# A change to a kernel

A Trainium2 kernel in raw Bass. Each change is traced through the code before it is run; then its result is given, and at the end why.

## The inputs

The reference program's inputs, by name, type and shape:

~~~text
L0_attn_x: float32 [8, 512, 128]
L0_attn_w_qkv: float32 [384, 128]
L0_attn_w_out: float32 [128, 128]
L0_ffn_w1_w: float32 [512, 128]
L0_ffn_w1_s: float32 [512]
L0_ffn_w2_w: float32 [512, 128]
L0_ffn_w2_s: float32 [512]
L0_ffn_h1_w: float32 [512, 512]
L0_ffn_h1_s: float32 [512]
L0_ffn_h2_w: float32 [512, 512]
L0_ffn_h2_s: float32 [512]
L0_ffn_w3_w: float32 [128, 512]
L0_ffn_w3_s: float32 [128]
L1_attn_Wq: float32 [128, 1024]
L1_attn_Wk: float32 [128, 1024]
L1_attn_Wv: float32 [128, 1024]
L1_attn_W_pre_th: float32 [16, 16]
L1_attn_W_post_th: float32 [16, 16]
L1_attn_mem_k: float32 [16, 4, 64]
L1_attn_mem_v: float32 [16, 4, 64]
L1_attn_head_scale_params: float32 [1, 16, 1, 1]
L1_attn_Wg: float32 [128, 1024]
L1_attn_bg: float32 [1024]
L1_attn_Wo: float32 [1024, 128]
L1_ffn_gate_w: float32 [16, 128]
L1_ffn_w1: float32 [16, 64, 128]
L1_ffn_w3: float32 [16, 64, 128]
L1_ffn_w2: float32 [16, 128, 64]
L1_ffn_sw1: float32 [64, 128]
L1_ffn_sw3: float32 [64, 128]
L1_ffn_sw2: float32 [128, 64]
~~~

## The kernel

This version passes the check below. Parts that the changes do not touch are left out, as marked.

~~~python
from contextlib import ExitStack
from math import erf, exp, pi, sqrt
import numpy as np
import concourse.bass as bass
from concourse import mybir
F32 = mybir.dt.float32
BF16 = mybir.dt.bfloat16
ALU = mybir.AluOpType
ACT = mybir.ActivationFunctionType
X = mybir.AxisListType.X
P = 128
B, S, D = 8, 512, 128
TT = S // P
EPS = 1e-5
LOW = -1.0e30
LOWEST = -3.0e38
H0, HD0 = 16, 8
PAIRS = H0 // 2
SCALE0 = 1.0 / HD0 ** 0.5
SETS = 2
HS = H0 // SETS
SUM_COLS = 2 * HD0
V_COLS = 3 * SUM_COLS
Q_PARTS = (0, 0, 1, 1, 0, 2)
K_PARTS = (0, 1, 0, 1, 2, 0)
SLOTS = len(Q_PARTS)
MAX_ROW = SLOTS * HD0
STACK = MAX_ROW + 3
E_SLOTS = 3
HID0 = 512
KC = HID0 // P
H1, HD1, MEM, TOPK = 16, 64, 4, 64
NC = H1 * HD1 // P
J = MEM + S
QK_SCALE = 10.0
R8 = P // H1
SUBS = S // R8
PER_TILE = P // R8
GROUP = 4
RB = 64
PER_BLOCK = RB // R8
ROUNDS = TOPK // 8
TILE_ORDER = (3, 1, 0, 2)
SEQ = [PER_TILE * t + u for t in TILE_ORDER for u in range(PER_TILE)]
PAIR = 2
STEPS = SUBS // PAIR
STEPS_TILE, STEPS_BLOCK = PER_TILE // PAIR, PER_BLOCK // PAIR
SCORES_AT = {1: 0, 0: H1 * (MEM + P * 3), 2: 0, 3: 0}
SCORES_N = H1 * (MEM + P * 3) + H1 * (MEM + P)
MIX_SLOTS, X_SLOTS, E1_SLOTS, A_SLOTS = 4, 8, 4, 4
LIVE = 3
NARROW_FROM = 12
WINDOW = 16
AIM = TOPK - (WINDOW + 1) / 2
DAMP = (0.8, 0.6, 0.4)
COUNTS = len(DAMP)
EXPERTS, HID1, TOP_E = 16, 64, 4
MC = EXPERTS * HID1 // P
PAD_E = 8
def width(n):
    return MEM + GROUP * R8 * (n // GROUP + 1)
def narrow(n):
    return n >= NARROW_FROM
def ahead(s):
    out = [("vx", s)] if s <= TT else []
    for o in range(TT):
        t, at = TILE_ORDER[o], STEPS_TILE * (o - 1)
        if s == STEPS_TILE * o + STEPS_TILE // 2 + 1:
            out.append(("g", t))
        per, begin = (3, at) if o > 1 else (8, at + STEPS_TILE - 3)
        if o and s >= begin:
            out += [("qk", t, g) for g in range(H1) if g // per == s - begin]
    return out
def opening(full):
    out = []
    for g in range(H1):
        if g % 2 == 0 and not full:
            k = g // 2
            out += [("keys", 0), ("keys", 1), ("qnorm",)] if k == 0 else [("keys", k + 1)] if k + 1 < NC else []
        out.append(("qk", TILE_ORDER[0], g))
    return out
def pieces(w):
    return [(0, w)] if w <= 512 else [(0, w // 2), (w // 2, w - w // 2)]
class Ring:
    def __init__(self, keys):
        self.order = {k: n for n, k in enumerate(keys)}
        assert len(self.order) == len(keys)
    def bank(self, key):
        return self.order[key] % 2
    def nth(self, key):
        return self.order[key] + 1
def weight_layout():
    sizes = dict(wq=P, wqs=P, wk=P, wks=P, wv=P, wo0=SETS * P, w1s=KC, w2s=KC, h1s=KC, h2s=KC, w3s=P,
                 Wk=H1 * HD1, Wq=H1 * HD1, Wv=H1 * HD1, Wg=H1 * HD1, bg=NC, hs=P, Wo=NC * P, memk=NC * MEM,
                 pre=P, post=P, gate=EXPERTS)
    const = dict(rope_c=S, rope_s=S, ident=P, heads=P, sums=P, pick=2 * H1 - 2, first=SUBS, slope=SUBS, rank=WINDOW)
    return sizes, const
def columns(sizes):
    at, out = 0, {}
    for k, n in sizes.items():
        out[k] = (at, at + n)
        at += n
    return out, at
def network(nc, xT_d, x_d, w_d, c_d, cb_d, memv_d, ffn1_d, ffn2_d, moe_d, parts_d, maxes_d, out_d):
    W_AT, W_N = columns(weight_layout()[0])
    C_AT, C_N = columns(weight_layout()[1])
    F1_AT, F1_N = columns(dict(w1=HID0, w2=HID0, h1=KC * HID0))
    F2_AT, F2_N = columns(dict(h2=KC * HID0, w3=KC * P))
    M_AT, M_N = columns(dict(w1=MC * P + HID1, w3=MC * P + HID1, w2=(MC + 1) * P, spread=MC * P))
    with ExitStack() as ctx:
        def sb(name, shape, dt=F32):
            return ctx.enter_context(nc.sbuf_tensor(name, shape, dt))
        def sem(name):
            s = ctx.enter_context(nc.semaphore(name))
            sems.append(s)
            return s
# ... lines 117 to 119 left out
        CB_N = 3 * P + GROUP * GROUP * R8
# ... lines 121 to 123 left out
        def w(name):
            a, b = W_AT[name]
            return wts[:, a:b]
        def c(name):
            a, b = C_AT[name]
            return cst[:, a:b]
        ident = c("ident")
        identb, mask_s, mask_t = cstb[:, 0:P], cstb[:, P:2 * P], cstb[:, 2 * P:3 * P]
        mix_mask = cstb[:, 3 * P:].rearrange("p (v j) -> p v j", v=GROUP)
        tokens = sb("tokens", [P, 3 * S])
# ... lines 134 to 146 left out
        dots = sb("dots", [P, SCORES_N])
        at2 = sb("at2", [P, TT * H1 * RB])
        tail = sb("tail", [MEM, H1, RB // 2])
        gate = sb("gate", [P, NC, P])
        mixin = sb("mixin", [P, MIX_SLOTS, J])
# ... lines 152 to 191 left out
        stacks = kT[:, 0:PAIRS * S].bitcast(BF16).rearrange("p (z a s) -> p z a s", z=2, a=PAIRS)
        q_stack, k_stack = stacks[:, 0], stacks[:, 1]
        rope_t = at2[:, 0:2 * S].rearrange("p (z s) -> p z s", z=2)
        rot = at2[:, 2 * S:4 * S].rearrange("p (z s) -> p z s", z=2)
        parts = at2[:, 4 * S:7 * S].bitcast(BF16).rearrange("p (z k s) -> p z k s", z=2, k=3)
        part_t = at2[:, 7 * S:8 * S]
        E_N = S + 3 * P + 2 * P + P
        E_OFF = [0, S, S + 3 * P, S + 5 * P]
        exps = vx[:, 0:E_SLOTS * E_N].rearrange("p (z n) -> p z n", z=E_SLOTS)
        v_pad = dots[:, F1_N:F1_N + TT * PAIRS * V_COLS].rearrange("p (k a n) -> p k a n", k=TT, a=PAIRS)
        sums_in = og[:, :, :].rearrange("p (g c) s -> p g (c s)", g=SETS)
        free = F1_N + TT * PAIRS * V_COLS
        out0 = dots[:, free:free + SETS * S].rearrange("p (g s) -> p g s", g=SETS)
        rec0 = dots[:, free + SETS * S:free + 3 * S]
        row_max = dots[:, free + 3 * S:free + 3 * S + TT * H0].rearrange("p (t h) -> p t h", t=TT)
        k_rows = at2[:, 0:TT * H1 * HD1].rearrange("p (t n) -> p t n", t=TT)
        k_squares = squares[:, 0:H1 * HD1].rearrange("p (h d) -> p h d", h=H1)
        k_norm = og[:, 0, 0:TT * H1].rearrange("p (t h) -> p t h", t=TT)
        q_norm = og[0:H1, NC // 2:].rearrange("h c s -> h (c s)")
        Q_SLOTS = 4
        def squares_of(k):
            z = k % Q_SLOTS
            return squares[:, S * (2 + z):S * (3 + z)] if z < 2 else gate[:, 4 * z - 8:4 * z - 4].rearrange("p c s -> p (c s)")
        max_parts = squares[0:HS, 0:SETS * 3 * S // 2].bitcast(BF16).rearrange("h (g k s) -> h g k s", g=SETS, k=3)
        neg_rows = squares[0:HS, SETS * 3 * S // 2:]
        neg_left = rec0[0:HS]
        def f1(name):
            a, b = F1_AT[name]
            return dots[:, a:b]
        def f2(name):
            a, b = F2_AT[name]
            return at2[:, a:b]
        silu0 = kT[:, 0:KC * S].rearrange("p (c s) -> p c s", c=KC)
        hid = qT[:, 0:KC * S].rearrange("p (c s) -> p c s", c=KC)
        gelu1 = kT[:, KC * S:2 * KC * S].rearrange("p (c s) -> p c s", c=KC)
        gelu2 = qT[:, KC * S:2 * KC * S].rearrange("p (c s) -> p c s", c=KC)
        def mw(name):
            a, b = M_AT[name]
            return dots[:, a:b]
        silu1 = qT[:, 0:2 * S].rearrange("p (z s) -> p z s", z=2)
        gated = qT[:, 2 * S:4 * S].rearrange("p (z s) -> p z s", z=2)
        acts = vx[:, 0:(MC + 1) * S].rearrange("p (c s) -> p c s", c=MC + 1)
        comb_T = qT[0:EXPERTS, 4 * S:5 * S]
        logit_m = sb("logit_m", [P, TT])
        def small(z, n):
            return dots[:, M_N + P * z:M_N + P * z + TT * n].rearrange("p (t e) -> p t e", t=TT)
        logits, comb, top_e, rest_e = small(0, EXPERTS), small(1, EXPERTS), small(2, 8), small(3, EXPERTS + PAD_E)
        gates_e = sb("gates_e", [P, TT, EXPERTS + PAD_E])
        sum_e = sb("sum_e", [P, TT])
        rec_e = sb("rec_e", [P, TT])
        banks_a = [ctx.enter_context(nc.psum_tensor(f"pa{i}", [P, 512], F32)) for i in range(2)]
        banks_o = [ctx.enter_context(nc.psum_tensor(f"po{i}", [P, 512], F32)) for i in range(2)]
        banks_m = [ctx.enter_context(nc.psum_tensor(f"pm{i}", [P, 512], F32)) for i in range(2)]
        banks_t = [ctx.enter_context(nc.psum_tensor(f"pt{i}", [P, 512], F32)) for i in range(2)]
        def scores_keys(full):
            def banks(what):
                return [what + (z,) for z in range(len(pieces(MEM + P * (what[1] + 1))) if what[0] == "qk" else 2)]
            a = [x for what in opening(full) if what[0] == "qk" and what[2] % 2 == 0 for x in banks(what)]
            o = [x for what in opening(full) if what[0] != "qk" or what[2] % 2 for x in (banks(what) if what[0] == "qk" else [what])]
            for s in range(STEPS + 3):
                for what in ahead(s):
                    a += banks(what)
                if s >= 3 and has_tail(s - 3):
                    a.append(("tail", s - 3))
            o += [x for r in range(S // RB) for x in [("av", r)] + ([("wo", r // 2)] if r % 2 else [])]
            m = [("mix", i, z) for i in range(SUBS) for z in range(len(pieces(width(SEQ[i]))))]
            return a, o, m, [("post", i) for i in range(SUBS)]
        def has_tail(s):
            return SEQ[PAIR * s] % PER_TILE >= PER_TILE - GROUP
        KEYS, KEYS_AGAIN = scores_keys(False), scores_keys(True)
        FRONT_A = (["v"] + [("st", h, k) for h in range(H0) for k in range(TT)] + ["x1T"]
                   + [("f1", k) for k in range(KC)] + [("h1", k) for k in range(KC)] + [("h2", k) for k in range(KC)] + ["x2T"]
                   + [("k", t, z) for t in range(TT) for z in range(2)] + [("q", k) for k in range(NC)] + ["qs"])
        S_FIRST = [(i, h) for i in range(TT) for h in range(HS)]
        S_SECOND = [(i, h) for i in range(TT) for h in range(HS, H0)]
        S_BESIDE = 6
        def after_product(t, k):
            n, i = (TT - 1) * (MC + 1), (MC + 1) * t + k
            return S_FIRST[len(S_FIRST) * i // n:len(S_FIRST) * (i + 1) // n]
        START_O = ["rq", "rqs", "rk", "rks"]
        FRONT_O = ([("s",) + k for k in S_SECOND] + [("mT", 1)]
                   + [("den", 0), ("den", 1), "y0"]
                   + [("f2", k) for k in range(KC)] + ["y1"])
        EXPERTS_A = ["x3T"] + [("m1", k) for k in range(MC + 1)] + ["y3"]
        EXPERTS_O = (["lg", "cT"] + [x for k in range(MC + 1) for x in [("m3", k)] + ([("cb", k)] if k < MC else [])]
                     + [("s",) + k for k in S_FIRST] + [("mT", 0)])
        RINGS = [Ring(FRONT_A + KEYS[0]), Ring(FRONT_O + KEYS[1] + ["bad"]), Ring(KEYS[2]), Ring(KEYS[3])]
        RINGS_AGAIN = [Ring(k) for k in KEYS_AGAIN]
        RING_START = Ring(START_O + [("s",) + k for k in S_FIRST] + [("mT", 0)])
        RINGS_EXPERTS = [Ring(EXPERTS_A), Ring(START_O + EXPERTS_O)]
        w_in = sem("w_in")
        init_done = sem("init_done")
        pre_done = sem("pre_done")
        x_in = sem("x_in")
        a_full, a_free = sem("a_full"), sem("a_free")
        o_full, o_free = sem("o_full"), sem("o_free")
        m_full, m_free = sem("m_full"), sem("m_free")
        t_full, t_free = sem("t_full"), sem("t_free")
        v_chain = sem("v_chain")
        g_chain = sem("g_chain")
        rot_done = sem("rot_done")
        parts_done = sem("parts_done")
        parts_out = sem("parts_out")
        stack_in = sem("stack_in")
        rows_done = sem("rows_done")
        rows_out = sem("rows_out")
        rows_in = sem("rows_in")
        av0_done = sem("av0_done")
        sums_done = sem("sums_done")
        out0_done = sem("out0_done")
        var_done = sem("var_done")
        rstd_done = sem("rstd_done")
        x1_done, x2_done, x3_done, x4_done = (sem(f"x{i}_done") for i in range(1, 5))
        ffn_in = sem("ffn_in")
        moe_in = sem("moe_in")
        k_summed = sem("k_summed")
        k_rooted = sem("k_rooted")
        k_normed = sem("k_normed")
        q_sq = sem("q_sq")
        q_summed = sem("q_summed")
        rq_done = sem("rq_done")
# ... lines 313 to 328 left out
            def __init__(self, eng, s):
                self.eng, self.sem, self.n = eng, s, 0
            def mark(self, ins):
                self.n += 1
                ins.then_inc(self.sem, 1)
                return self.n
            def after(self, n):
                self.eng.wait_ge(self.sem, n)
            def link(self, ins):
                self.after(self.mark(ins))
        with nc.Block() as block:
            @block.sync
            def _(sp):
                sp.dma_start(wts[:, :], w_d).then_inc(w_in, 16)
                sp.dma_start(cst[:, :], c_d).then_inc(w_in, 16)
                sp.dma_start(dots[:, 0:CB_N + 2 * P], cb_d).then_inc(w_in, 16)
                sp.dma_start(memv[:, :], memv_d).then_inc(w_in, 16)
            @block.gpsimd
            def _(pool):
                nc.gpsimd.memset(xe[:, 0:MEM], 0.0)
                nc.gpsimd.memset(powers[:, 0:TT], -0.5)
                nc.gpsimd.memset(powers[:, TT:TT + PAIR], 0.5)
                nc.gpsimd.memset(powers[:, TT + PAIR:], -1.0)
                nc.gpsimd.memset(gates_e[:, :, :], -1.0).then_inc(init_done, 1)
                pool.wait_ge(w_in, 64)
                nc.gpsimd.tensor_tensor(sq[:, 0, 0:NC * MEM], w("memk"), w("memk"), ALU.mult).then_inc(pre_done, 1)
            @block.tensor
            def _(pe):
                pe.wait_ge(w_in, 64)
                pe.wait_ge(pre_done, 1)
                nc.tensor.matmul(banks_a[0][:, 0:NC * MEM], c("heads"), sq[:, 0, 0:NC * MEM], start=True,
                                 stop=True).then_inc(a_full, 1)
            @block.scalar
            def _(act):
                act.wait_ge(a_full, 1)
                nc.scalar.activation(nr[:, 0, 0:NC * MEM], banks_a[0][:, 0:NC * MEM], ACT.Sqrt).then_inc(a_free, 1)
            @block.vector
            def _(dve):
# ... lines 367 to 374 left out
                n = nr[:, 0, 0:NC * MEM]
                chain.link(nc.vector.tensor_scalar(n, n, 1e-12, None, ALU.max))
                chain.link(nc.vector.reciprocal(n, n))
                chain.link(nc.vector.tensor_tensor(memk_n[:, :], w("memk"), n, ALU.mult))
        def clear_semaphores():
            engines = (nc.sync, nc.scalar, nc.vector, nc.gpsimd, nc.tensor)
            for i, s in enumerate(sems):
                engines[i % len(engines)].sem_clear(s)
            nc.all_engine_barrier()
        clear_semaphores()
        def empty_banks(pe, A, O):
            def a_bank(key):
                if A.nth(key) > 2:
                    pe.wait_ge(a_free, A.nth(key) - 2)
                return banks_a[A.bank(key)]
            def o_bank(key):
                if O.nth(key) > 2:
                    pe.wait_ge(o_free, O.nth(key) - 2)
                return banks_o[O.bank(key)]
            return a_bank, o_bank
        def turned(bank, src):
            for t in range(TT):
                ins = nc.tensor.transpose(bank[:, P * t:P * t + P], src[:, t, :], ident)
            ins.then_inc(a_full, 1)
        def inverse_root(pool, k):
            pool.wait_ge(var_done, k + 1)
            nc.gpsimd.tensor_tensor(rstd[:, :], var[:, :], powers[:, 0:TT], ALU.pow).then_inc(rstd_done, 1)
# ... lines 402 to 414 left out
        def rows(bank):
            return bank[:, :].rearrange("p (t d) -> p t d", t=TT)
        def pair_of(s):
            return [(z, PAIR * s + z, SEQ[PAIR * s + z]) for z in range(PAIR)]
        def last_piece(n):
            return len(pieces(width(n))) - 1
        SEARCHED = [s for s in range(STEPS) if narrow(SEQ[PAIR * s])]
        def searched(s, full):
            return not full and s in SEARCHED
        def scores_sync(sp, R):
            A, O, M, T = R
# ... lines 426 to 452 left out
            def first_threshold(s):
                q, p, n = SEARCHED.index(s), s % LIVE, SEQ[PAIR * s]
                pool.wait_ge(moments_done, q + 1)
                chain.link(nc.gpsimd.tensor_tensor(spread_[:, p], meanvar[:, p, :, 1], powers[:, TT:TT + PAIR], ALU.pow))
                nc.gpsimd.tensor_tensor(slope_[:, p], spread_[:, p], c("slope")[:, n:n + PAIR], ALU.mult)
                chain.link(nc.gpsimd.tensor_tensor(shift[:, p], spread_[:, p], c("first")[:, n:n + PAIR], ALU.mult))
                nc.gpsimd.tensor_tensor(thr[:, p], meanvar[:, p, :, 0], shift[:, p], ALU.add).then_inc(thr_ready, 1)
            def corrected(s, r):
                q, p, n = SEARCHED.index(s), s % LIVE, SEQ[PAIR * s]
                pool.wait_ge(counted[r], q + 1)
                chain.link(nc.gpsimd.tensor_scalar(shift[:, p], signs[:, p], 2 * AIM - width(n), DAMP[r], ALU.add, ALU.mult))
                chain.link(nc.gpsimd.tensor_tensor(shift[:, p], shift[:, p], slope_[:, p], ALU.mult))
                nc.gpsimd.tensor_tensor(thr[:, p], thr[:, p], shift[:, p], ALU.add).then_inc(thr_done[r], 1)
# ... lines 466 to 476 left out
        def scores_tensor(pe, R, full):
            A, O, M, T = R
            a_bank, o_bank = empty_banks(pe, A, O)
            def head(t, g, bank_of):
                at = HD1 * (g % 2)
                for z, (j0, jn) in enumerate(pieces(MEM + P * (t + 1))):
                    ins = nc.tensor.matmul(bank_of(("qk", t, g, z))[:, 0:jn], qT_v[at:at + HD1, g // 2, P * t:P * t + P],
                                           kT_v[at:at + HD1, g // 2, j0:j0 + jn], start=True, stop=True)
                    ins.then_inc(a_full if bank_of is a_bank else o_full, 1)
            def open_scores():
                for what in opening(full):
                    if what[0] == "keys":
                        k, bank = what[1], o_bank(what)
                        for t in range(TT):
                            ins = nc.tensor.transpose(bank[:, P * t:P * t + P], k_rows[:, t, P * k:P * k + P], ident)
                        ins.then_inc(o_full, 1)
                    elif what[0] == "qnorm":
                        pe.wait_ge(a_free, A.nth("qs"))
                        bank = o_bank(what)
                        for t in range(TT):
                            ins = nc.tensor.transpose(bank[:, H1 * t:H1 * t + H1], q_norm[:, P * t:P * t + P], ident[0:H1, 0:H1])
                        ins.then_inc(o_full, 1)
                    else:
                        if what[2] % 2 == 0 and not full:
# ... lines 501 to 525 left out
            def mix(m, n):
                pe.wait_ge(mix_in[m % MIX_SLOTS], 16 * (m // MIX_SLOTS + 1))
                for z, (j0, jn) in enumerate(pieces(width(n))):
                    last = z == last_piece(n)
                    if M.nth(("mix", m, z)) > 2:
                        pe.wait_ge(m_free, M.nth(("mix", m, z)) - 2)
                    bank = banks_m[M.bank(("mix", m, z))]
                    ins = nc.tensor.matmul(bank[:, 0:jn], pre_b[:, :], mixin[:, m % MIX_SLOTS, j0:j0 + jn], start=True, stop=not last)
                    if last:
                        ins = nc.tensor.matmul(bank[:, jn - GROUP * R8:jn], identb, mix_mask[:, n % GROUP], start=False, stop=True)
                    ins.then_inc(m_full, 1)
# ... lines 537 to 553 left out
            def values(r):
# ... lines 555 to 561 left out
                for h in range(H1):
# ... lines 563 to 566 left out
                    if odd:
                        ins = nc.tensor.matmul(bank[at:at + HD1, col + RB // 2:col + RB], vx_v[0:MEM, t + 1, HD1 * h:HD1 * h + HD1],
                                               tail[:, h, :], start=False, stop=True)
                ins.then_inc(o_full, 1)
            def project(o):
                pe.wait_ge(o_free, O.nth(("av", 2 * o + 1)))
                bank = o_bank(("wo", o))
                for k in range(NC):
                    ins = nc.tensor.matmul(bank[:, 0:P], og[:, k, :], w("Wo")[:, P * k:P * k + P], start=k == 0, stop=k == NC - 1)
                ins.then_inc(o_full, 1)
            open_scores()
            for s in range(-1, STEPS + STEPS_BLOCK + 2):
# ... lines 579 to 592 left out
        def scores_scalar(act, R, full):
            A, O, M, T = R
            def gates(t):
                o = TILE_ORDER.index(t)
                if o:
                    act.wait_ge(o_free, O.nth(("av", 2 * o - 1)))
                for z in range(2):
                    act.wait_ge(a_full, A.nth(("g", t, z)))
                    bank = banks_a[A.bank(("g", t, z))]
                    for k in range(NC // 2):
                        kk = NC // 2 * z + k
                        ins = nc.scalar.activation(gate[:, kk], bank[:, P * k:P * k + P], ACT.Tanh, scale=0.5, bias=w("bg")[:, kk:kk + 1])
                    ins.then_inc(a_free, 1)
            def values(k):
                rows = min(P, J - P * k)
                for z in range(2):
                    act.wait_ge(a_full, A.nth(("vx", k, z)))
                    nc.scalar.copy(vx_v[0:rows, k, 512 * z:512 * z + 512], banks_a[A.bank(("vx", k, z))][0:rows, :]).then_inc(a_free, 1)
            def head(t, g):
                o = TILE_ORDER.index(t)
                wt = MEM + P * (t + 1)
                if g == 0 and o:
                    for s in mix_in:
                        act.wait_ge(s, 16 * max(o - 1, 1) * PER_TILE // MIX_SLOTS)
                for z, (j0, jn) in enumerate(pieces(wt)):
                    key = ("qk", t, g, z)
                    act.wait_ge(a_full, A.nth(key))
                    at = SCORES_AT[t] + g * wt + j0
                    nc.scalar.activation(dots[:, at:at + jn], banks_a[A.bank(key)][:, 0:jn], ACT.Copy,
                                         scale=rq[:, t, g:g + 1]).then_inc(a_free, 1)
            def gates_and_heads(s):
                for what in ahead(s):
                    if what[0] == "g":
                        gates(what[1])
                    elif what[0] == "vx":
                        values(what[1])
                    else:
                        head(what[1], what[2])
            def mixed(s):
                if PAIR * s >= X_SLOTS:
                    act.wait_ge(summed, s + 1 - X_SLOTS // PAIR)
                for y, m, n in pair_of(s):
                    for z, (j0, jn) in enumerate(pieces(width(n))):
                        act.wait_ge(m_full, M.nth(("mix", m, z)))
                        nc.scalar.copy(xs[m % X_SLOTS][:, j0:j0 + jn], banks_m[M.bank(("mix", m, z))][:, 0:jn]).then_inc(m_free, 1)
            def count(s, r):
                q = SEARCHED.index(s)
                act.wait_ge(thr_done[r - 1] if r else thr_ready, q + 1)
                if r == 0 and PAIR * s >= E1_SLOTS:
                    act.wait_ge(summed, s + 1 - E1_SLOTS // PAIR)
                for z, m, n in pair_of(s):
                    ins = nc.scalar.activation(ex[m % E1_SLOTS][:, 0:width(n)], xs[m % X_SLOTS][:, 0:width(n)], ACT.Sign, scale=-1.0,
                                               bias=thr[:, s % LIVE, z:z + 1], accum_out=signs[:, s % LIVE, z:z + 1])
                ins.then_inc(counted[r], 1)
            def exponentials(s):
                act.wait_ge(negm_done, s + 1)
                if searched(s, full):
                    act.wait_ge(thr_done[-1], SEARCHED.index(s) + 1)
                elif PAIR * s >= E1_SLOTS:
                    act.wait_ge(summed, s + 1 - E1_SLOTS // PAIR)
                for z, m, n in pair_of(s):
                    nc.scalar.activation(ex[m % E1_SLOTS][:, 0:width(n)], xs[m % X_SLOTS][:, 0:width(n)], ACT.Exp,
                                         bias=negm[:, s % LIVE, z:z + 1]).then_inc(ex_done, 1)
            def posted(s):
                r = s // STEPS_BLOCK
                if s % STEPS_BLOCK == 0 and r:
                    act.wait_ge(o_full, O.nth(("av", r - 1)))
                for z, m, n in pair_of(s):
                    t, u = n // PER_TILE, n % PER_BLOCK
# ... lines 662 to 689 left out
        def scores_vector(dve, chain, R, full):
            A, O, M, T = R
            def maxima(s):
                p, search = s % LIVE, searched(s, full)
                for z, m, n in pair_of(s):
                    dve.wait_ge(m_free, M.nth(("mix", m, last_piece(n))))
                    found = chain.mark(nc.vector.max(out=top[:, p, z], in_=xs[m % X_SLOTS][:, 0:width(n)]))
                    if search:
                        seen = chain.mark(nc.vector.bn_stats(moments[:, p, z], xs[m % X_SLOTS][:, 0:width(n) - GROUP * R8:2]))
                chain.after(found)
                nc.vector.tensor_scalar(negm[:, p], top[:, p, :, 0], -1.0, None, ALU.mult).then_inc(negm_done, 1)
                if search:
                    chain.after(seen)
                    for z in range(PAIR):
                        ins = nc.vector.bn_aggr(meanvar[:, p, z], moments[:, p, z])
                    ins.then_inc(moments_done, 1)
            def in_turn(s):
# ... lines 707 to 710 left out
                for _ in range(ROUNDS - 1):
# ... lines 712 to 716 left out
                    for z in range(PAIR):
                        chain.after(done[z])
                        done[z] = chain.mark(nc.vector.max(out=t8[z], in_=src[z]))
                chain.after(done[-1])
                return [best[:, z, 7:8] for z in range(PAIR)]
            def near_threshold(s):
# ... lines 723 to 732 left out
                for k in range(WINDOW // 8):
                    for z in range(PAIR):
                        chain.after(done[z])
                        done[z] = chain.mark(nc.vector.max(out=best[:, z, 8 * k:8 * k + 8], in_=left[z][:, 0:wn]))
                    if k < WINDOW // 8 - 1:
                        for z in range(PAIR):
# ... lines 739 to 767 left out
            def gated_rows(r):
                o, odd = divmod(r, 2)
                dve.wait_ge(o_full, O.nth(("av", r)))
                dve.wait_ge(a_free, A.nth(("g", TILE_ORDER[o], 1)))
                bank = banks_o[O.bank(("av", r))]
                nc.vector.scalar_tensor_tensor(out=og[:, :, RB * odd:RB * odd + RB], in0=gate[:, :, RB * odd:RB * odd + RB], scalar=1.0,
                                               in1=bank[:, :].rearrange("p (c i) -> p c i", c=NC), op0=ALU.add, op1=ALU.mult).then_inc(o_free, 1)
            def residual(o):
                t = TILE_ORDER[o]
                dve.wait_ge(o_full, O.nth(("wo", o)))
                nc.vector.tensor_tensor(res[:, t], banks_o[O.bank(("wo", o))][:, 0:P], x2[:, t], ALU.add).then_inc(o_free, 1)
            for what in opening(full):
                if what[0] == "keys":
                    dve.wait_ge(o_full, O.nth(what))
                    nc.vector.tensor_copy(kT_v[:, what[1], MEM:J], banks_o[O.bank(what)][:, :]).then_inc(o_free, 1)
                elif what[0] == "qnorm":
                    r = rq[:, :, :].rearrange("p t h -> p (t h)")
                    dve.wait_ge(o_full, O.nth(what))
                    nc.vector.tensor_scalar(r, banks_o[O.bank(what)][:, 0:TT * H1], 1e-12, None, ALU.max).then_inc(o_free, 1)
                    dve.wait_ge(o_free, O.nth(what))
                    chain.link(nc.vector.reciprocal(r, r))
                    nc.vector.tensor_scalar(r, r, QK_SCALE, None, ALU.mult).then_inc(rq_done, 1)
                    dve.wait_ge(rq_done, 1)
                elif what[2] % 2:
                    t, g = what[1:]
                    for z, (j0, jn) in enumerate(pieces(MEM + P * (t + 1))):
                        at = SCORES_AT[t] + g * (MEM + P * (t + 1)) + j0
                        dve.wait_ge(o_full, O.nth(what + (z,)))
                        nc.vector.tensor_scalar(dots[:, at:at + jn], banks_o[O.bank(what + (z,))][:, 0:jn], rq[:, t, g:g + 1], None,
                                                ALU.mult).then_inc(o_free, 1)
            dve.wait_ge(zero_done, 1)
# ... lines 799 to 807 left out
        def start_sync(sp, b):
            sp.dma_start(xT, xT_d[b]).then_inc(x_in, 16)
            sp.dma_start(x0, x_d[b].rearrange("p (t d) -> p t d", t=TT)).then_inc(x_in, 16)
        def stack_sync(sp):
            for z, (stack, slots) in enumerate(((q_stack, Q_PARTS), (k_stack, K_PARTS))):
                sp.wait_ge(parts_done, z + 1)
                sp.dma_start(parts_d[z], parts[:, z].rearrange("p k s -> p (k s)")).then_inc(parts_out, 16)
                sp.wait_ge(parts_out, 16 * (z + 1))
                for slot, part in enumerate(slots):
                    heads = parts_d[z][:, part * S:(part + 1) * S].rearrange("(a h d) s -> h d a s", h=2, d=HD0)
                    for hp in range(2):
                        at = RB * hp + HD0 * slot
                        sp.dma_start(stack[at:at + HD0], heads[hp]).then_inc(stack_in, 16)
            sp.wait_ge(stack_in, 16 * 4 * SLOTS)
        def start_gpsimd(chain, pool):
            for z in range(2):
                pool.wait_ge(rot_done, z + 1)
                chain.link(nc.gpsimd.tensor_copy(parts[:, z, 0], rot[:, z]))
                chain.link(nc.gpsimd.tensor_tensor(part_t, rot[:, z], parts[:, z, 0], ALU.subtract))
                chain.link(nc.gpsimd.tensor_copy(parts[:, z, 1], part_t))
                chain.link(nc.gpsimd.tensor_tensor(part_t, part_t, parts[:, z, 1], ALU.subtract))
                nc.gpsimd.tensor_copy(parts[:, z, 2], part_t).then_inc(parts_done, 1)
        def start_tensor(pe, o_bank):
            pe.wait_ge(x_in, 32)
            for key, name in (("rq", "wq"), ("rqs", "wqs"), ("rk", "wk"), ("rks", "wks")):
                nc.tensor.matmul(o_bank(key)[:, :], w(name), xT[:, :], start=True, stop=True).then_inc(o_full, 1)
        def start_vector(dve, filled, O):
            for z, (k0, k1) in enumerate((("rq", "rqs"), ("rk", "rks"))):
                bank = filled(k0)
                if z:
                    dve.wait_ge(rot_done, z)
                nc.vector.tensor_tensor(rope_t[:, 0], bank[:, :], c("rope_c"), ALU.mult).then_inc(o_free, 1)
                bank = filled(k1)
                nc.vector.tensor_tensor(rope_t[:, 1], bank[:, :], c("rope_s"), ALU.mult).then_inc(o_free, 1)
                dve.wait_ge(o_free, O.nth(k1))
                nc.vector.tensor_tensor(rot[:, z], rope_t[:, 0], rope_t[:, 1], ALU.add).then_inc(rot_done, 1)
        def rows_sync(sp, g):
            sp.wait_ge(rows_done, 1)
            sp.dma_start(maxes_d[g], max_parts[:, g].rearrange("h k s -> h (k s)")).then_inc(rows_out, 16)
            sp.wait_ge(rows_out, 16)
            rows = maxes_d[g].rearrange("(a h) (k s) -> h k a s", h=2, k=3)
            for hp in range(2):
                at = RB * hp + MAX_ROW
                sp.dma_start(q_stack[at:at + 3, HS // 2 * g:HS // 2 * (g + 1)], rows[hp]).then_inc(rows_in, 16)
        def rows_scores(o_bank, i, h):
            bank = o_bank(("s", i, h))
            at = RB * (h % 2)
            nc.tensor.matmul(bank[:, 0:P * (i + 1)], q_stack[at:at + MAX_ROW, h // 2, P * i:P * i + P],
                             k_stack[at:at + MAX_ROW, h // 2, 0:P * (i + 1)], start=True, stop=False)
            nc.tensor.matmul(bank[:, P * i:P * i + P], identb, mask_s, start=False, stop=True).then_inc(o_full, 1)
        def maxima(pe, O, o_bank, g):
            pe.wait_ge(o_free, O.nth(("s", TT - 1, HS * (g + 1) - 1)))
            bank = o_bank(("mT", g))
            for i in range(TT):
                ins = nc.tensor.transpose(bank[0:HS, P * i:P * i + P], row_max[:, i, HS * g:HS * (g + 1)], ident)
            ins.then_inc(o_full, 1)
        def row_maximum(filled, i, h):
            bank = filled(("s", i, h))
            nc.vector.tensor_reduce(row_max[:, i, h:h + 1], bank[:, 0:P * (i + 1)], X, ALU.max).then_inc(o_free, 1)
        def split_maxima(dve, chain, O, filled, g):
            bank = filled(("mT", g))
            nc.vector.tensor_scalar(neg_rows, bank[0:HS, :], -1.0, None, ALU.mult).then_inc(o_free, 1)
            dve.wait_ge(o_free, O.nth(("mT", g)))
            chain.link(nc.vector.tensor_copy(max_parts[:, g, 0], neg_rows))
            chain.link(nc.vector.tensor_tensor(neg_left, neg_rows, max_parts[:, g, 0], ALU.subtract))
            chain.link(nc.vector.tensor_copy(max_parts[:, g, 1], neg_left))
            chain.link(nc.vector.tensor_tensor(neg_left, neg_left, max_parts[:, g, 1], ALU.subtract))
            nc.vector.tensor_copy(max_parts[:, g, 2], neg_left).then_inc(rows_done, 1)
        def start(block):
            @block.sync
            def _(sp):
                start_sync(sp, 0)
                stack_sync(sp)
                rows_sync(sp, 0)
                sp.wait_ge(rows_in, 32)
            @block.gpsimd
            def _(pool):
                nc.gpsimd.memset(k_stack, 1.0)
                start_gpsimd(Chain(pool, g_chain), pool)
            @block.tensor
            def _(pe):
                o_bank = empty_banks(pe, None, RING_START)[1]
                start_tensor(pe, o_bank)
                pe.wait_ge(stack_in, 16 * 4 * SLOTS)
                for i, h in S_FIRST:
                    rows_scores(o_bank, i, h)
                maxima(pe, RING_START, o_bank, 0)
            @block.vector
            def _(dve):
                def filled(key):
                    dve.wait_ge(o_full, RING_START.nth(key))
                    return banks_o[RING_START.bank(key)]
                start_vector(dve, filled, RING_START)
                for i, h in S_FIRST:
                    row_maximum(filled, i, h)
                split_maxima(dve, Chain(dve, v_chain), RING_START, filled, 0)
        def front(block):
            A, O, M, T = RINGS
            @block.sync
            def _(sp):
                sp.dma_start(dots[:, 0:F1_N], ffn1_d).then_inc(ffn_in, 16)
                sp.dma_start(at2[:, 0:F2_N], ffn2_d).then_inc(ffn_in, 16)
                rows_sync(sp, 1)
                scores_sync(sp, RINGS)
            @block.gpsimd
            def _(pool):
# ... lines 914 to 919 left out
                for k in range(NC):
# ... lines 921 to 923 left out
                    nc.gpsimd.tensor_tensor(squares_of(k), qT_v[:, k, :], qT_v[:, k, :], ALU.mult).then_inc(q_sq, 1)
                scores_gpsimd(pool, chain, RINGS, False)
            @block.tensor
            def _(pe):
# ... lines 928 to 932 left out
                def columns_scores(h):
                    at = RB * (h % 2)
                    for k in range(TT):
                        bank = a_bank(("st", h, k))
                        nc.tensor.matmul(bank[:, 0:S - P * k], k_stack[at:at + STACK, h // 2, P * k:P * k + P],
                                         q_stack[at:at + STACK, h // 2, P * k:S], start=True, stop=False)
                        nc.tensor.matmul(bank[:, 0:P], identb, mask_t, start=False, stop=True).then_inc(a_full, 1)
                def values0(h):
                    pe.wait_ge(a_free, A.nth(("st", h, TT - 1)))
                    a, odd = divmod(h, 2)
                    at = 2 * SUM_COLS * (a % (HS // 2))
                    for k in range(TT):
                        ins = nc.tensor.matmul(banks_t[h // HS][at:at + 2 * SUM_COLS, P * k:S],
                                               v_pad[:, k, a, SUM_COLS * odd:SUM_COLS * odd + 2 * SUM_COLS],
                                               exps[:, h % E_SLOTS, E_OFF[k]:E_OFF[k] + S - P * k],
                                               start=not odd and k == 0, stop=odd == 1 and k == TT - 1)
                    ins.then_inc(av0_done, 1)
                def sums_beside(g):
                    pe.wait_ge(sums_done, g + 1)
                    nc.tensor.matmul(o_bank(("den", g))[:, :], c("sums"), sums_in[:, g], start=True, stop=True).then_inc(o_full, 1)
                pe.wait_ge(init_done, 1)
                for h in range(H0 + 1):
                    if h < H0:
                        if h == HS:
                            pe.wait_ge(rows_in, 32)
                        columns_scores(h)
                    for i, h2 in S_SECOND[S_BESIDE * h:S_BESIDE * (h + 1)]:
                        rows_scores(o_bank, i, h2)
                    if S_BESIDE * h < len(S_SECOND) <= S_BESIDE * (h + 1):
                        maxima(pe, O, o_bank, 1)
                    if h:
                        values0(h - 1)
                    if h == HS + 1:
                        sums_beside(0)
                sums_beside(1)
                pe.wait_ge(out0_done, SETS)
                bank = o_bank("y0")
                for t in range(TT):
                    for g in range(SETS):
                        ins = nc.tensor.matmul(bank[:, P * t:P * t + P], out0[:, g, P * t:P * t + P], w("wo0")[:, P * g:P * g + P],
                                               start=g == 0, stop=g == SETS - 1)
                ins.then_inc(o_full, 1)
                pe.wait_ge(x1_done, 1)
                turned(a_bank("x1T"), x1)
                pe.wait_ge(ffn_in, 32)
                pe.wait_ge(a_free, A.nth("x1T"))
                for k in range(KC):
                    nc.tensor.matmul(a_bank(("f1", k))[:, :], f1("w1")[:, P * k:P * k + P], xT1[:, :], start=True,
                                     stop=True).then_inc(a_full, 1)
                    nc.tensor.matmul(o_bank(("f2", k))[:, :], f1("w2")[:, P * k:P * k + P], xT1[:, :], start=True,
                                     stop=True).then_inc(o_full, 1)
                pe.wait_ge(o_free, O.nth(("f2", KC - 1)))
                def hidden(name, wgt, src):
                    for k in range(KC):
                        bank = a_bank((name, k))
                        for j in range(KC):
                            ins = nc.tensor.matmul(bank[:, :], wgt[:, HID0 * j + P * k:HID0 * j + P * k + P], src[:, j, :],
                                                   start=j == 0, stop=j == KC - 1)
                        ins.then_inc(a_full, 1)
# ... lines 992 to 996 left out
                for t in range(TT):
                    for j in range(KC):
                        ins = nc.tensor.matmul(bank[:, P * t:P * t + P], gelu2[:, j, P * t:P * t + P], f2("w3")[:, P * j:P * j + P],
                                               start=j == 0, stop=j == KC - 1)
                ins.then_inc(o_full, 1)
                pe.wait_ge(x2_done, 1)
                turned(a_bank("x2T"), x2)
# ... lines 1004 to 1019 left out
                pe.wait_ge(worst_done, 1)
                nc.tensor.matmul(o_bank("bad")[0:1, 0:P], worst[:, :], ident, start=True, stop=True).then_inc(o_full, 1)
            @block.scalar
            def _(act):
                def filled(key):
                    act.wait_ge(a_full, A.nth(key))
                    return banks_a[A.bank(key)]
                def copied(key, dst, src=slice(0, 512)):
                    nc.scalar.copy(dst, filled(key)[:, src]).then_inc(a_free, 1)
# ... lines 1029 to 1059 left out
            def _(dve):
                chain = Chain(dve, v_chain)
                def filled(key):
                    dve.wait_ge(o_full, O.nth(key))
                    return banks_o[O.bank(key)]
                for i, h in S_SECOND:
                    row_maximum(filled, i, h)
                split_maxima(dve, chain, O, filled, 1)
                for g in range(SETS):
                    dve.wait_ge(av0_done, HS * (g + 1))
                    nc.vector.tensor_copy(sums_in[:, g], banks_t[g][:, :]).then_inc(sums_done, 1)
                    bank = filled(("den", g))
# ... lines 1072 to 1108 left out
                chain.link(nc.vector.tensor_tensor(off[:, :], off[:, :], off[:, :], ALU.mult))
                nc.vector.tensor_reduce(worst[:, :], off[:, :], X, ALU.max).then_inc(worst_done, 1)
                bank = filled("bad")
                chain.link(nc.vector.tensor_reduce(flag_f[:, :], bank[0:1, 0:P], X, ALU.max))
# ... lines 1113 to 1115 left out
            def _(sp):
                scores_sync(sp, RINGS_AGAIN)
            @block.gpsimd
            def _(pool):
                scores_gpsimd(pool, Chain(pool, g_chain), RINGS_AGAIN, True)
            @block.tensor
            def _(pe):
                scores_tensor(pe, RINGS_AGAIN, True)
            @block.scalar
            def _(act):
                scores_scalar(act, RINGS_AGAIN, True)
            @block.vector
            def _(dve):
                scores_vector(dve, Chain(dve, v_chain), RINGS_AGAIN, True)
        def experts(b, block):
            A, O = RINGS_EXPERTS
            @block.sync
            def _(sp):
                start_sync(sp, b + 1)
                sp.dma_start(dots[:, 0:M_N], moe_d).then_inc(moe_in, 16)
                stack_sync(sp)
                rows_sync(sp, 0)
                sp.wait_ge(rows_in, 32)
                sp.wait_ge(x4_done, 1)
                sp.dma_start(out_d[b].rearrange("(t p) d -> p t d", p=P), x4[:, :, :]).then_inc(y_out, 16)
                sp.wait_ge(y_out, 16)
            @block.gpsimd
            def _(pool):
                inverse_root(pool, 0)
                nc.gpsimd.memset(k_stack, 1.0)
                start_gpsimd(Chain(pool, g_chain), pool)
                inverse_root(pool, 1)
            @block.tensor
            def _(pe):
# ... lines 1150 to 1155 left out
                for t in range(TT):
                    ins = nc.tensor.matmul(bank[:, EXPERTS * t:EXPERTS * (t + 1)], xT3[:, P * t:P * t + P], w("gate"), start=True, stop=True)
                ins.then_inc(o_full, 1)
                pe.wait_ge(moe_in, 16)
                pe.wait_ge(comb_done, 1)
                bank = o_bank("cT")
                for t in range(TT):
                    ins = nc.tensor.transpose(bank[0:EXPERTS, P * t:P * t + P], comb[:, t, :], ident)
                ins.then_inc(o_full, 1)
                pe.wait_ge(o_free, O.nth("cT"))
                for k in range(MC + 1):
# ... lines 1167 to 1169 left out
                    nc.tensor.matmul(o_bank(("m3", k))[0:n, :], mw("w3")[:, P * k:P * k + n], xT3[:, :], start=True,
                                     stop=True).then_inc(o_full, 1)
                    if k < MC:
                        nc.tensor.matmul(o_bank(("cb", k))[:, :], mw("spread")[0:EXPERTS, P * k:P * k + P], comb_T, start=True,
                                         stop=True).then_inc(o_full, 1)
                pe.wait_ge(o_free, O.nth(("m3", MC)))
                pe.wait_ge(stack_in, 16 * 4 * SLOTS)
# ... lines 1177 to 1189 left out
                def filled(key):
                    act.wait_ge(a_full, A.nth(key))
                    return banks_a[A.bank(key)]
# ... lines 1193 to 1202 left out
            def _(dve):
                chain = Chain(dve, v_chain)
                def filled(key):
                    dve.wait_ge(o_full, O.nth(key))
                    return banks_o[O.bank(key)]
                norm(dve, chain, 0, x3, x3_done)
# ... lines 1209 to 1270 left out
    sums = q[:, None] == q[None, :] // SUM_COLS * SUM_COLS + HD0 + q[None, :] % HD0
# ... lines 1272 to 1278 left out
    mask_s = np.where(q[None, :] > q[:, None], LOW, 0.0)
# ... lines 1280 to 1284 left out
    def quantile(share):
        lo, hi = -10.0, 10.0
        for _ in range(60):
            mid = (lo + hi) / 2
            lo, hi = (mid, hi) if (1 + erf(mid / sqrt(2))) / 2 < share else (lo, mid)
        return lo
# ... lines 1291 to 1296 left out
def laid_out(a):
# ... lines 1298 to 1301 left out
    def cols(v):
        return v.reshape(-1, P).T
    def chunked(m):
        return m.reshape(-1, P, m.shape[1]).transpose(1, 0, 2).reshape(P, -1)
# ... lines 1306 to 1309 left out
    pre = np.tile(a["L1_attn_W_pre_th"].T, (R8, R8))
    post = np.tile(np.repeat(a["L1_attn_W_post_th"].T, R8, axis=1), (R8, 1))
# ... lines 1312 to 1328 left out
def kernel(**inputs):
# ... lines 1330 to 1334 left out
    d = {k: nc.dram_tensor(f"{k}_dram", v.shape, mybir.dt.from_np(v.dtype), kind="ExternalInput").ap() for k, v in arrays.items()}
    parts = nc.dram_tensor("parts_dram", [2, P, 3 * S], BF16, kind="Internal").ap()
    maxes = nc.dram_tensor("maxes_dram", [SETS, HS, 3 * S], BF16, kind="Internal").ap()
    out = nc.dram_tensor("out_dram", [B, S, D], F32, kind="ExternalOutput").ap()
# ... lines 1339 to 1342 left out
~~~

## The check

Each version is built for the chip and then run in the instruction-level simulator with its race detector on. The run must end, and the outputs must be finite and agree with the reference within bounds. A version can fail by a data race, a semaphore race, a deadlock, NaN or inf, wrong values, a read of memory that it has not written, or a refusal by the build. The simulator fills memory that was never written with NaN and refuses most reads of bytes that still belong to an earlier tile.

## Change 1, to the kernel above

~~~diff
--- before.py
+++ after.py
@@ -262,9 +262,11 @@
         FRONT_A = (["v"] + [("st", h, k) for h in range(H0) for k in range(TT)] + ["x1T"]
                    + [("f1", k) for k in range(KC)] + [("h1", k) for k in range(KC)] + [("h2", k) for k in range(KC)] + ["x2T"]
                    + [("k", t, z) for t in range(TT) for z in range(2)] + [("q", k) for k in range(NC)] + ["qs"])
-        S_FIRST = [(i, h) for i in range(TT) for h in range(HS)]
-        S_SECOND = [(i, h) for i in range(TT) for h in range(HS, H0)]
-        S_BESIDE = 6
+        def abreast(i):
+            return TT // (i + 1)
+        S_FIRST = [(i, h) for i in range(TT) for h in range(0, HS, abreast(i))]
+        S_SECOND = [(i, h) for i in range(TT) for h in range(HS, H0, abreast(i))]
+        S_BESIDE = 4
         def after_product(t, k):
             n, i = (TT - 1) * (MC + 1), (MC + 1) * t + k
             return S_FIRST[len(S_FIRST) * i // n:len(S_FIRST) * (i + 1) // n]
@@ -850,11 +852,13 @@
                 at = RB * hp + MAX_ROW
                 sp.dma_start(q_stack[at:at + 3, HS // 2 * g:HS // 2 * (g + 1)], rows[hp]).then_inc(rows_in, 16)
         def rows_scores(o_bank, i, h):
-            bank = o_bank(("s", i, h))
-            at = RB * (h % 2)
-            nc.tensor.matmul(bank[:, 0:P * (i + 1)], q_stack[at:at + MAX_ROW, h // 2, P * i:P * i + P],
-                             k_stack[at:at + MAX_ROW, h // 2, 0:P * (i + 1)], start=True, stop=False)
-            nc.tensor.matmul(bank[:, P * i:P * i + P], identb, mask_s, start=False, stop=True).then_inc(o_full, 1)
+            bank, w = o_bank(("s", i, h)), P * (i + 1)
+            for n in range(abreast(i)):
+                a, odd = divmod(h + n, 2)
+                nc.tensor.matmul(bank[:, w * n:w * n + w], q_stack[RB * odd:RB * odd + MAX_ROW, a, P * i:P * i + P],
+                                 k_stack[RB * odd:RB * odd + MAX_ROW, a, 0:w], start=True, stop=False)
+                ins = nc.tensor.matmul(bank[:, w * n + P * i:w * n + w], identb, mask_s, start=False, stop=True)
+            ins.then_inc(o_full, 1)
         def maxima(pe, O, o_bank, g):
             pe.wait_ge(o_free, O.nth(("s", TT - 1, HS * (g + 1) - 1)))
             bank = o_bank(("mT", g))
@@ -862,8 +866,9 @@
                 ins = nc.tensor.transpose(bank[0:HS, P * i:P * i + P], row_max[:, i, HS * g:HS * (g + 1)], ident)
             ins.then_inc(o_full, 1)
         def row_maximum(filled, i, h):
-            bank = filled(("s", i, h))
-            nc.vector.tensor_reduce(row_max[:, i, h:h + 1], bank[:, 0:P * (i + 1)], X, ALU.max).then_inc(o_free, 1)
+            bank, n = filled(("s", i, h)), abreast(i)
+            scores = bank[:, 0:P * (i + 1) * n].rearrange("p (h w) -> p h w", h=n)
+            nc.vector.tensor_reduce(row_max[:, i, h:h + n], scores, X, ALU.max).then_inc(o_free, 1)
         def split_maxima(dve, chain, O, filled, g):
             bank = filled(("mT", g))
             nc.vector.tensor_scalar(neg_rows, bank[0:HS, :], -1.0, None, ALU.mult).then_inc(o_free, 1)
~~~

### Trace

1. Hunks in order.
   - Hunk 1 adds `abreast(i) = TT // (i + 1)`. It thins `S_FIRST` and `S_SECOND` to one key per group of heads and sets `S_BESIDE` to 4. It touches the key lists of the `o` rings, so the counts on `o_full` and `o_free` and the bank parity of `banks_o`.
   - Hunk 2 rewrites `rows_scores`: several heads side by side in one `banks_o` bank, with one `o_full` increment per key.
   - Hunk 3 rewrites `row_maximum`: one 3-D reduce from the bank into `row_max[:, i, h:h + n]`, with one `o_free` increment.

2. Key lists. `abreast` gives 4, 2, 1, 1 for i = 0..3.
   - `S_FIRST` has h = 0, 4 at i=0; 0, 2, 4, 6 at i=1; and 0..7 at i=2 and i=3. That is 2+4+8+8 = 22 keys.
   - `S_SECOND` is the same with h shifted by 8, so (0,8), (0,12), (1,8), and so on, again 22.
   - Every head is covered once: (0,4) takes heads 4..7, (0,12) takes 12..15, (1,14) takes 14 and 15.
   - The keys are unique, so the length assertion in `Ring` holds.

3. Is some key named elsewhere now gone? `maxima` asks for `O.nth(("s", TT - 1, HS * (g + 1) - 1))`, which is (3,7) or (3,15). Both exist because `abreast(3)` is 1, and each is the last key of its list. Waiting for its `o_free` number therefore covers every reduce before it on the vector queue.

4. Ring counts, in the start block.
   - `START_O` holds numbers 1..4, S_FIRST 5..26, and `("mT", 0)` is 27.
   - PE issues four projections, 22 groups, then `maxima`.
   - Each printed producer makes one `o_full` increment per key, since `ins.then_inc(o_full, 1)` now stands after the loop over n. The vector frees each key once.
   - First trip: key (0,0) has nth 5, so `o_bank` waits for `o_free` 3. That is the "rk" reader, which used the same parity.
   - Middle: (2,0) is 4+7 = 11 and waits for 9, key (1,4).
   - Last: (3,7) is 26 and waits for 24. `mT` first waits for 26.

5. Front block.
   - `FRONT_O` begins with 22 keys, then `("mT", 1)` as 23 and `("den", 0)` as 24. The list shrinks by ten, an even number, so the later banks keep their parity and all numbers are computed through `nth`.
   - The loop takes `S_SECOND[4h:4h + 4]`: h=0 takes 0..3, h=4 takes 16..19, h=5 takes 20 and 21.
   - The test `S_BESIDE * h < len(S_SECOND) <= S_BESIDE * (h + 1)` is true only at h=5 (20 < 22 <= 24), so `maxima(pe, O, o_bank, 1)` runs once, after all keys.
   - Could PE block? `rows_in` is awaited at h=8 and `sums_beside(0)` comes at h=9, both after h=5. The vector runs its 22 reduces and `split_maxima` without a dependence on later PE work. Those feed `rows_done`, then `rows_sync(sp, 1)`. The chain ends.

6. Experts block.
   - `after_product` has n = 3*9 = 27 with MC = 8. At i=0 the slice is [0:0], at i=13 it is [10:11], at i=26 it is [21:22].
   - For t=3, i runs 27..35 and the slices start at 22 or later, hence are empty.
   - The adjacent ends match, so each key comes once and in ring order, before `("mT", 0)`. The lines that call this and the matching vector loop are left out; the printed helper derives everything from the list's length.

7. PSUM extent.
   - i=0 uses 4*128 = 512 columns, i=1 uses 2*256 = 512, i=2 uses 384 and i=3 uses 512. None passes the 512 fp32 columns of a bank.
   - The mask lands at `w * n + P * i : w * n + w`. For i=0, n=3 that is 384..512; for i=1, n=1 it is 384..512; for i=3, n=0 it is again 384..512. The width is 128 each time, equal to `mask_s`.

8. Does the second head's `start=True` spoil the first head's sum?
   - The Trainium skill on PSUM says a first matmul clears the written bits of the whole 2 KiB bank on the quadrants it writes, but not the data.
   - For i=1, head 0 writes 0..255 and its mask adds on 128..255 while those bits are set. Only then does head 1 clear the bits and write 256..511, and its mask adds on 384..511.
   - No later matmul adds into the columns of head 0. The groups follow one another and are never open together, so all the data survive.

9. Row tiles. Head n even reads partitions 0..47 and head n odd reads 64..111, both now into one bank. The Trainium skill on PSUM warns that two TensorE writes from different row tiles into one bank and quadrant may collide. Can the two be in flight together? Between them stands `matmul(bank[:, w * n + P * i:w * n + w], identb, mask_s, ...)`, whose operands span all 128 partitions and so all row groups. The order per pair is low rows, full array, high rows, full array. The TensorE page says matmuls start and end in program order, and the overlap of row tiles it describes is between tiles on disjoint row groups. The full-array matmul shares row groups with both neighbours, so the two narrow ones are not adjacent. The mixture of a narrow matmul and a full one in a bank stays within one head's group. The page has no measurement of this exact sequence, so a small doubt remains.

10. Operands of the new matmuls. `a, odd = divmod(h + n, 2)` gives for (0,12), n=3: head 15, a=7, odd=1, partitions 64..111, within the eight pairs. The rows read are the 48 slot rows, filled by `stack_sync`. PE waits for `stack_in` in the start block and in the experts block before this work; the front block reuses the stacks. Rows 48..50, which `rows_sync` rewrites, lie outside `MAX_ROW`, so no read meets that DMA. The local `w` hides the function `w` only inside `rows_scores`, which does not call it.

11. `row_maximum`. For (0,4) the input is [128, 4, 128] and the output `row_max[:, 0, 4:8]`; for (2,5) they are [128, 1, 384] and [128, 1]. The reduce over X takes the innermost axis, one value per head. It reads just the columns written: 384 for i=2, never 512. VectorE may read fp32 PSUM, and it writes SBUF. `filled` waits on `o_full` of the key, raised by the last matmul of the group; matmuls complete in order, so the earlier heads are written as well. `maxima` transposes `row_max[:, i, HS * g:HS * (g + 1)]`, eight columns per i, all written by step 2.

12. Weighing. Counts, banks, columns, bits and coverage all close on printed lines. The riskiest new access is the pair of row tiles sharing a bank, closed by the full-array `identb` matmul between them. The unprinted experts loops are the other uncertainty, and the shared lists limit it. The forecast is a pass.

Verdict before the run: it passes the check (chance of passing: 88 in 100).

### Result

The version failed with a data race.

~~~text
PsumBankConflict: PSUM bank conflict (core 0): PE WRITE(po0) and the earlier PE WRITE(po0) both use PSUM bank 2, partitions 0-31, and nothing orders them: the earlier instruction is PE instruction #6 and engine PE is only synchronized with PE instructions through #5. PSUM collision: two Tensor Engine matmuls from different row tiles (stationary operands at SBUF partitions 0 and 64, tiling mode 64x128) write the same PSUM bank quadrant (partitions 0-127 and 0-127) without ordering. The PE array runs different row tiles of one tiling mode concurrently; on trn2 this is NRT error 1004 (PSUM_COLLISION) at 4 or more fp32 columns per matmul and silently wrong sums at 1-2 columns.
Prior Instruction I-253 :  PE Matmult wait:S[o_free]>=3 out=[dt.float32@po0_set:[[512, 128], [1, 128]]] in=[dt.bfloat16@kT_set+4096:[[8256, 48], [1, 128]], dt.bfloat16@kT_set:[[8256, 48], [1, 128]]] start_tensor_calc=True stop_tensor_calc=False tile_size=(64, 128) tile_position=(0, 0) 
Current Instruction I-255 :  PE Matmult out=[dt.float32@po0_set+128:[[512, 128], [1, 128]]] in=[dt.bfloat16@kT_set+532480:[[8256, 48], [1, 128]], dt.bfloat16@kT_set+528384:[[8256, 48], [1, 128]]] start_tensor_calc=True stop_tensor_calc=False tile_size=(64, 128) tile_position=(64, 0) 
~~~

## Why change 1 failed

Another version passed the same check. Against the failing version:

~~~diff
--- before.py
+++ after.py
@@ -264,8 +264,8 @@
                    + [("k", t, z) for t in range(TT) for z in range(2)] + [("q", k) for k in range(NC)] + ["qs"])
         def abreast(i):
             return TT // (i + 1)
-        S_FIRST = [(i, h) for i in range(TT) for h in range(0, HS, abreast(i))]
-        S_SECOND = [(i, h) for i in range(TT) for h in range(HS, H0, abreast(i))]
+        S_FIRST, S_SECOND = ([(i, h) for i in range(TT) for h in range(HS * g, HS * (g + 1)) if (h - HS * g) // 2 % abreast(i) == 0]
+                             for g in range(SETS))
         S_BESIDE = 4
         def after_product(t, k):
             n, i = (TT - 1) * (MC + 1), (MC + 1) * t + k
@@ -854,7 +854,7 @@
         def rows_scores(o_bank, i, h):
             bank, w = o_bank(("s", i, h)), P * (i + 1)
             for n in range(abreast(i)):
-                a, odd = divmod(h + n, 2)
+                a, odd = divmod(h + 2 * n, 2)
                 nc.tensor.matmul(bank[:, w * n:w * n + w], q_stack[RB * odd:RB * odd + MAX_ROW, a, P * i:P * i + P],
                                  k_stack[RB * odd:RB * odd + MAX_ROW, a, 0:w], start=True, stop=False)
                 ins = nc.tensor.matmul(bank[:, w * n + P * i:w * n + w], identb, mask_s, start=False, stop=True)
@@ -868,7 +868,7 @@
         def row_maximum(filled, i, h):
             bank, n = filled(("s", i, h)), abreast(i)
             scores = bank[:, 0:P * (i + 1) * n].rearrange("p (h w) -> p h w", h=n)
-            nc.vector.tensor_reduce(row_max[:, i, h:h + n], scores, X, ALU.max).then_inc(o_free, 1)
+            nc.vector.tensor_reduce(row_max[:, i, h:h + 2 * n - 1:2], scores, X, ALU.max).then_inc(o_free, 1)
         def split_maxima(dve, chain, O, filled, g):
             bank = filled(("mT", g))
             nc.vector.tensor_scalar(neg_rows, bank[0:HS, :], -1.0, None, ALU.mult).then_inc(o_free, 1)
~~~

`rows_scores` writes several neighbouring heads into one bank. With `a, odd = divmod(h + n, 2)`, key (0,0) has head 0 reading partitions 0 to 47 and head 1 reading 64 to 111, so their tiles are 64x128 at rows 0 and 64. Key (0,0) is fifth in its ring, hence po0 and `S[o_free]>=3`, which is I-253. I-255 is head 1: its output is po0+128, and its inputs start 64 * 8256 = 528384 further on. No semaphore wait stands between them. The `identb` matmul of head 0 does, but the checker does not count it as ordering.

The deciding rule is stated by the message and by the Trainium skill's PSUM page: different row tiles of one tiling mode may not write one bank and quadrant at once, and software must synchronise them.

The repair takes `h + 2 * n`, so every head in a bank has one parity and one row tile. The new key list and the stride-2 `row_max` slice match that. The other parity gets another bank, and a bank is reused only after its `o_free` wait. The cause is removed, not hidden.

Chip: unclear. The skill reports error 1004 or wrong sums for colliding row tiles.

The trace in hindsight. Step 9 went wrong. It found the exact pair and quoted the PSUM warning, then closed it with "The full-array matmul shares row groups with both neighbours, so the two narrow ones are not adjacent." That a full-array matmul in between serves as the required synchronisation was assumed. Start and completion in program order do not mean that one matmul has finished before the next begins, since the TensorE page shows tiles overlapping about 4 ns apart. Its sentence that the mixture of a narrow matmul and a full one "stays within one head's group" is also false: for i = 0 and i = 1 the full `identb` matmul of one head is followed in the same bank by the narrow matmul of the next head. The step itself noted that the sequence was unmeasured, yet the forecast stayed at 88.

The printed code showed the danger: `RB * odd` alternates within one bank, and the only `o_bank` wait is ahead of the loop. Previously each turn of a bank held one head, and reuse waited on `o_free`.

The recounted numbers hold: 22 keys per list, (2,0) as 11 waiting for 9, slices [10:11] and [21:22], and 512 columns at most. Step 8 on the written bits also stands.

To carry over. When a change packs several matmul groups into one PSUM bank, list the start partition of each stationary operand.
